# A change to a kernel

A Trainium2 kernel in raw Bass. Each change is traced through the code before it is run; then its result is given, and at the end why.

## The inputs

From the reference program:

~~~python
kernel_name = 'mk_perceiver_d1_seqx_r4_dd0b7d'
~~~

The reference program's inputs, by name, type and shape:

~~~text
x: float32 [16, 64, 256]
ctx_1024: float32 [16, 1601, 256]
L0_xattn_Wq: float32 [256, 512]
L0_xattn_Wk: float32 [256, 512]
L0_xattn_Wv: float32 [256, 512]
L0_xattn_Wo: float32 [512, 256]
L0_xattn_bo: float32 [256]
L0_attn_Wq: float32 [256, 256]
L0_attn_bq: float32 [256]
L0_attn_Wk: float32 [256, 256]
L0_attn_bk: float32 [256]
L0_attn_Wv: float32 [256, 256]
L0_attn_bv: float32 [256]
L0_attn_Wo: float32 [256, 256]
L0_attn_bo: float32 [256]
L0_ffn_w_gate: float32 [1024, 256]
L0_ffn_w_up: float32 [1024, 256]
L0_ffn_w_down: float32 [256, 1024]
~~~

## The kernel

This version passes the check below. Parts that the changes do not touch are left out, as marked.

~~~python
from contextlib import ExitStack
import concourse.bass as bass
from concourse import mybir
F32 = mybir.dt.float32
F32R = mybir.dt.float32r
BF16 = mybir.dt.bfloat16
ACT = mybir.ActivationFunctionType
ALU = mybir.AluOpType
AX = mybir.AxisListType
P = 128
BANK = 512
ROUND = 1.5 * 2.0 ** 23
MASKED = -1e30
def perceiver_layer(nc, a, out):
    NB, S, D = a["x"].shape
    M = a["ctx_nat"].shape[1]
    HID = a["xWq"].shape[1]
    DH = 64
    NH = HID // DH
    SCALE = DH ** -0.5
    KD = D // P
    NJ = NH // 2
    NQ = NH * S
    NT = -(-M // P)
# ... lines 25 to 29 left out
    ROWS = NB * S
# ... lines 31 to 33 left out
    AH, AD = 16, D // 16
    HO = P // AD
    F = a["w_gate"].shape[1]
    FT = F // P
# ... lines 38 to 41 left out
    with ExitStack() as ctx:
# ... lines 43 to 46 left out
        halves = [ctx.enter_context(nc.psum_tensor(name, [P, 4, BANK], F32)) for name in ("low", "high")]
# ... lines 48 to 77 left out
        rinv = sb("rinv", [P, NJ, 2, S])
# ... lines 79 to 87 left out
        xnT, wq = (prob1[:, at:at + KD * n].rearrange("p (k r) -> p k r", k=KD)
                   for at, n in ((RT * D, ROWS), (RT * D + KD * ROWS, HID)))
# ... lines 90 to 95 left out
        causal2 = sb("causal2", [P, 2, S])
        causal = sb("causal", [P, S], BF16)
# ... lines 98 to 113 left out
        def in_prob(half, at, n):
            return (prob0, prob1)[half][:, at:at + 2 * n].rearrange("p (t d) -> p t d", t=2)
        x_a, xn_a = in_prob(1, 0, D), in_prob(1, 2 * D, D)
        at = 4 * D
        q_sb = in_prob(1, at, KD * P).rearrange("p t (o r) -> p t o r", o=KD)
        at += 2 * KD * P
        k2 = in_prob(1, at, 4 * P).rearrange("p t (o b j k) -> p t o b j k", o=KD, b=2, j=2)
        at += 8 * P
        pT = in_prob(1, at, AH * S).rearrange("p t (g r) -> p t g r", g=FT)
        at += 2 * AH * S
        soft = in_prob(1, at, AH * S)
        assert at + 2 * AH * S <= NT * NQ
# ... lines 126 to 129 left out
        cn_hi_f = cn_hi[:, :, :].rearrange("p t d -> p (t d)")
        cn_lo_f = cn_lo[:, :, :].rearrange("p t d -> p (t d)")
        def pair_parts(at, n, w):
            return tuple(f[:, at:at + n * w].rearrange("p (k r) -> p k r", k=n) for f in (cn_hi_f, cn_lo_f))
        h_in = pair_parts(0, NJ, PW)
        xT = pair_parts(NJ * PW, KD, PW)
        oT = pair_parts((NJ + KD) * PW, KD, PW)
        raw_n_f = raw_n[:, :, :, :].rearrange("p a t d -> p (a t d)")
        VC = 2 * AD + 2
        VW = 4 * FT * VC
        v_blk = raw_n_f[:, 0:VW].rearrange("p (t b g c) -> p t b g c", t=2, b=2, g=FT)
        o_sb = raw_n_f[:, VW:VW + 2 * D].rearrange("p (t d) -> p t d", t=2)
        at = VW + 2 * D
        bo2_bc = raw_n_f[:, at:at + D]
        hqT = raw_t[:, :, :, :].rearrange("p a k n -> p a (k n)").bitcast(BF16)[:, :, 0:F]
        a_ps, f_ps = ps[0:4], ps[4:8]
        a_all, f_all = halves
        nmax_a = sb("nmax_a", [P, 2, AH])
        rinv_a = sb("rinv_a", [P, 2, AH])
        stats_p = sb("stats_p", [P, 2, 2, 6])
        mv_p = sb("mv_p", [P, 2, 2, 2])
        var_p = sb("var_p", [P, 2, 2])
        rstd_p = sb("rstd_p", [P, 2, 2])
        spare = sb("spare", [P, 4])
        (amax, aclip, ainv, ascale, a2, c_h, hmax, hraw, habs, hinv, hscale, out_k) = (
            sb(name, [P, 2]) for name in ("amax", "aclip", "ainv", "ascale", "a2", "c_h", "hmax", "hraw", "habs", "hinv",
                                          "hscale", "out_k"))
        wkT = prob0[:, 8 * NQ:8 * NQ + NJ * D].rearrange("p (k n) -> p k n", k=NJ)
        wv = prob0[:, 10 * NQ:10 * NQ + KD * HID].rearrange("p (k n) -> p k n", k=KD)
        ld_x = [sem(f"ld_x{h}") for h in range(2)]
        ld_wq = sem("ld_wq")
        ld_wk = sem("ld_wk")
        ld_w = sem("ld_w")
        ld_t = [sem(f"ld_t{i}") for i in range(2)]
        ld_n = [sem(f"ld_n{i}") for i in range(2)]
        stored = sem("stored")
        ident_ok = sem("ident_ok")
        pads_ok = sem("pads_ok")
        ln_v = sem("ln_v")
        ln_p = sem("ln_p")
        xn_ok = sem("xn_ok")
        xt_ok = sem("xt_ok")
        xt_out = sem("xt_out")
        q_ok = sem("q_ok")
        q_out = sem("q_out")
        qs_hi_ok = sem("qs_hi_ok")
        qs_ok = sem("qs_ok")
        qp_ok = sem("qp_ok")
        qp_hi_ok = sem("qp_hi_ok")
        qp_lo_ok = sem("qp_lo_ok")
        t_hi_ok = sem("t_hi_ok")
        t_lo_ok = sem("t_lo_ok")
        n_hi_ok = sem("n_hi_ok")
        n_lo_ok = sem("n_lo_ok")
        score_ok = sem("score_ok")
        raw_ok = sem("raw_ok")
        bank_free = sem("bank_free")
        top_turned = sem("top_turned")
        row_top_ok = sem("row_top_ok")
        max_ok = sem("max_ok")
        shift_ok = sem("shift_ok")
        exp_ok = sem("exp_ok")
        pt_hi_ok = sem("pt_hi_ok")
        pt_lo_ok = sem("pt_lo_ok")
        pv_ok = sem("pv_ok")
        added = sem("added")
        sum_hi_ok = sem("sum_hi_ok")
        sum_lo_ok = sem("sum_lo_ok")
        sums_ok = sem("sums_ok")
        rinv_ok = sem("rinv_ok")
        acc_hi_ok = sem("acc_hi_ok")
        acc_lo_ok = sem("acc_lo_ok")
        w_hi_ok = sem("w_hi_ok")
        w_lo_ok = sem("w_lo_ok")
        ot_ok = sem("ot_ok")
# ... lines 205 to 211 stand in the diff
            "hinv", "hscale", "out_k", "hround", "ht", "ht_out", "y3", "x3")}
        ld_sq = [sem(f"ld_sq{n}") for n in range(3)]
        ld_f = [sem(f"ld_f{n}") for n in range(3)]
        ld_b = sem("ld_b")
        ld_bo2 = sem("ld_bo2")
        biasq_ok = sem("biasq_ok")
        own2_ok = sem("own2_ok")
        biask_ok = sem("biask_ok")
        sq_hi_ok = sem("sq_hi_ok")
        sq_lo_ok = sem("sq_lo_ok")
        zero_v = sem("zero_v")
        masks_ok = sem("masks_ok")
        sides_ok = sem("sides_ok")
        causal_ok = sem("causal_ok")
        wabs_ok = sem("wabs_ok")
        wsum_ok = sem("wsum_ok")
        wtotal_ok = sem("wtotal_ok")
        wmean_ok = sem("wmean_ok")
        wscale_ok = sem("wscale_ok")
        wclip_ok = sem("wclip_ok")
        wround_ok = sem("wround_ok")
        wq8_ok = sem("wq8_ok")
        hidk_ok = sem("hidk_ok")
        bo_ok = sem("bo_ok")
        def is_last(p):
            return isinstance(p, int) and p == RT // 2 - 1
        PAIRS = NB // 2
        def q_bank(h, j):
            return acc_ps[j] if h == 1 else acc_ps[2 + j % 2]
        def starts(b):
            return isinstance(b, int) and b == 0
        def more_than_one(b):
            return not (isinstance(b, int) and b < 2)
        NF = 2 * KD
        NA = NT - 1
        LEAD = 4
        EVEN = [[("score", 1, t + LEAD, t)] for t in range(9)] + [[("fold", k, h, 9 + 2 * k + h) for h in range(2)]
                                                                   for k in range(KD)] + [
            [("score", 2, 0, 13)], [("score", 2, 1, 14)]]
        ODD = [[("score", 1, 2, 15)], [("score", 1, 3, 16)], [("score", 1, 4, 17)],
               [("score", 1, 5, 18), ("score", 1, 6, 19)], [("score", 1, 7, 20)], [("score", 1, 8, 21)],
               [("score", 1, 9, 22), ("score", 1, 10, 23)], [("score", 1, 11, 24)], [("score", 1, 12, 25)]] + [
            [("score", 2, u, 26 + u)] for u in range(LEAD)]
        USES = 30
        BEFORE = NT + LEAD
        def used(pair, i):
            return pair * USES + (BEFORE + i)
        def bank(i):
            return score_ps[(BEFORE + i) % 2]
        def pieces(par, t, more, last):
            out = []
            for kind, x, y, i in (EVEN, ODD)[par][t]:
                if kind == "fold" and more or kind == "score" and (more or par == 0 and x == 1 and last):
                    out.append((kind, x, y, i))
            return out
        y_first = [ps[0], None, ps[1], None]
        x_first = ps[1]
        last_pair = [b[:, :].rearrange("p (j b r) -> p j b r", j=2, b=2) for b in (acc_ps[1], acc_ps[3])]
        loop_pair = [b[:, :].rearrange("p (j b r) -> p j b r", j=2, b=2) for b in (acc_ps[3], acc_ps[2])]
        block = ctx.enter_context(nc.Block())
        def cols(t):
            return P if t < NT - 1 else LAST
        def home(par, t):
            i = NT * par + t
            return i % 3 if i < 2 * NT - 8 else (i - (2 * NT - 8)) % 4
        @block.sync
        def _(sp):
            def load_t(b, c):
                lo, hi = CH[c]
                sp.dma_start(raw_t[:, c % 2, :, 0:hi - lo],
                             a["ctx_t"][b, :, lo:hi].rearrange("(k p) m -> p k m", p=P)).then_inc(ld_t[c % 2], 16)
            def load_n(b, g):
                lo, hi = GR[g]
                if hi < NT:
                    sp.dma_start(raw_n[:, g % 2, :, :],
# ... lines 287 to 375 left out
        def _(pool):
# ... lines 377 to 392 left out
            def split_p(b, par, t):
                n, at = cols(t), home(par, t)
                pool.wait_ge(pt_hi_ok, b * NT + (t + 1))
                pool.tensor_tensor(pt_lo[0:n, at, :], prob[0:n, par, t, :], pt_hi[0:n, at, :].bitcast(F32),
# ... lines 397 to 405 left out
            def place_q(pair):
                pool.wait_ge(qs_hi_ok, pair + 1)
                pool.tensor_tensor(qs_lo, heads[:, :, bass.ds(pair * 2 * S, 2 * S)], qs_hi.bitcast(F32), ALU.subtract
# ... lines 409 to 428 left out
            for h in range(2):
                here = slice(h * RT // 2, (h + 1) * RT // 2)
# ... lines 431 to 440 left out
            pool.affine_select(out=causal2[:, :, :], in_=causal2[:, :, :], compare_op=ALU.is_ge, fill=MASKED,
                               base=0, pattern=[[-S, 2], [-1, S]], channel_multiplier=1).then_inc(masks_ok, 1)
            pool.affine_select(out=own[:, :], in_=own[:, :], compare_op=ALU.is_ge, fill=0.0,
                               base=0, pattern=[[-AD, HO]], channel_multiplier=1).then_inc(masks_ok, 1)
            pool.wait_ge(masks_ok, 5)
            pool.affine_select(out=own[:, :], in_=own[:, :], compare_op=ALU.is_ge, fill=0.0,
                               base=AD - 1, pattern=[[AD, HO]], channel_multiplier=-1).then_inc(masks_ok, 1)
            pool.wait_ge(xn_ok, RT)
            pool.wait_ge(ld_w, 32)
            pool.tensor_tensor(xs[:, :, :], xs[:, :, :], bo_bc.unsqueeze(1).broadcast_to([P, RT, D]),
                               ALU.add).then_inc(bo_ok, 1)
# ... lines 452 to 465 left out
            for h in range(2):
                pool.memset(v_blk[h * S:(h + 1) * S, :, :, :, 2 * AD + h:2 * AD + h + 1], 1.0).then_inc(zero_v, 1)
# ... lines 468 to 471 left out
            def add_bias(p):
# ... lines 473 to 476 left out
                pool.tensor_tensor(x_f, x_a, bo2_bc.unsqueeze(1).broadcast_to([P, 2, D]), ALU.add
# ... lines 478 to 492 left out
        def _(act):
# ... lines 494 to 533 left out
            def place_q(pair):
                if not starts(pair):
                    act.wait_ge(ot_ok, pair * 2 - 2)
                act.activation(qs_hi, heads[:, :, bass.ds(pair * 2 * S, 2 * S)], ACT.Copy).then_inc(qs_hi_ok, 1)
# ... lines 538 to 546 left out
            def scale_bias():
                act.wait_ge(ld_b, 48)
                act.activation(bias_q[:, :], bias_qkv[:, 0, :], ACT.Copy, scale=AD ** -0.5).then_inc(biasq_ok, 1)
            def batch(b, par, pair, more, last=False):
                more_n = not (last and par == 1)
                for t in range(NT):
                    for kind, x, y, i in pieces(par, t, more, last):
                        if kind == "score":
# ... lines 555 to 645 left out
            def take_qk(p):
                act.wait_ge(T["k_ps"], p + 1)
                for o in range(KD):
                    for j in range(2):
                        act.activation(k2[:, :, o, :, j, :],
                                       a_ps[0][:, o * PW:(o + 1) * PW].rearrange("p (t b s) -> p t b s", t=2, b=2),
                                       ACT.Identity, bias=bias_k2[:, o, j:j + 1], scale=own2[:, j:j + 1]
                                       ).then_inc(T["k2"], 1)
                act.wait_ge(T["q_ps"], p + 1)
                for o in range(KD):
                    act.activation(q_sb[:, :, o, :], a_ps[2][:, o * PW:(o + 1) * PW].rearrange("p (t r) -> p t r", t=2),
                                   ACT.Identity, bias=bias_q[:, o:o + 1], scale=AD ** -0.5).then_inc(T["q_sb"], 1)
            def take_v(p):
                for t in range(2):
                    act.wait_ge(T["v_ps"], p * 2 + (t + 1))
                    for b in range(2):
                        for h in range(2):
                            act.activation(
                                v_blk[h * S:(h + 1) * S, t, b, :, h * AD:(h + 1) * AD],
                                a_ps[2 * t + 1][b * S:(b + 1) * S, 0:D].rearrange("p (g h d) -> p g h d", h=2, d=AD)[:, :, h, :],
                                ACT.Copy).then_inc(T["v_sb"], 1)
# ... lines 667 to 675 left out
            def exp_turn(p):
                for t in range(2):
                    act.wait_ge(T["shifted"], p * 2 + (t + 1))
                    act.activation(soft[:, t, :], soft[:, t, :], ACT.Exp).then_inc(T["exp"], 1)
                for t in range(2):
                    act.wait_ge(T["turned"], p * 2 + (t + 1))
                    act.activation(pT[:, t, :, :].rearrange("p (n g) r -> p n (g r)", n=2),
                                   a_all[:, 2 * t:2 * t + 2, :], ACT.Copy).then_inc(T["turned_out"], 1)
# ... lines 684 to 688 left out
            def split_o(p):
                act.wait_ge(T["ot"], p + 1)
                for k in range(KD):
                    act.activation(oT[0][:, k, :], a_ps[1][:, k * PW:(k + 1) * PW], ACT.Identity,
# ... lines 693 to 698 left out
            def step(pa, pf):
                if pa is not None:
                    if pf is not None:
                        split_x(pa, a_ps[2])
                    take_qk(pa)
                    take_v(pa)
                    if pf is None:
                        split_acc(NB - 1, 1, 1)
                if pa is not None and not is_last(pa):
                    heads_in(pa + 1)
                if pf is None:
                    round_weights(0)
                    round_weights(1)
                if pf is not None:
                    take_gate(pf)
                    square_gate(pf)
                if pa is not None:
                    exp_turn(pa)
                if pf is None:
                    round_weights(2)
                if pa is not None:
                    split_o(pa)
                if pf is not None:
# ... lines 722 to 729 left out
        def _(dve):
# ... lines 731 to 740 left out
            def row_max(b, from_):
                dve.wait_ge(top_turned, b + 1)
                dve.tensor_reduce(row_top[:, :], from_[:, :].rearrange("p (j m) -> p j m", j=NJ), AX.X, ALU.max
# ... lines 744 to 750 left out
            def add_p(b, par, t):
# ... lines 752 to 757 left out
                dve.tensor_tensor(p_sum[0:n, :], prob[0:n, par, 0, :] if t == 1 else p_sum[0:n, :], prob[0:n, par, t, :],
                                  ALU.add).then_inc(added, 1)
# ... lines 760 to 763 left out
            def invert(b, par, from_):
                dve.wait_ge(sums_ok, b + 1)
                dve.reciprocal(rinv[:, :, par, :], from_[:, 0:NJ * S].rearrange("p (j r) -> p j r", j=NJ)
                               ).then_inc(rinv_ok, 1)
            def place_q(pair):
                q = heads[:, :, bass.ds(pair * 2 * S, 2 * S)]
# ... lines 770 to 781 left out
            def take_heads(pair, m, from_):
                dve.wait_ge(ot_ok, pair * 2 + (m + 1))
                dve.wait_ge(rinv_ok, pair * 2 + 2)
                for h in range(2):
                    rows = slice(h * DH, (h + 1) * DH)
                    dve.tensor_tensor(heads[rows, 2 * m:2 * m + 2, bass.ds(pair * 2 * S, 2 * S)]
                                      .rearrange("p j (b q) -> p j b q", b=2),
                                      from_[rows, :, :, h * S:(h + 1) * S], rinv[rows, 2 * m:2 * m + 2, :, :],
# ... lines 790 to 794 left out
            W_SUM_AT = {7: (0, 0), 8: (0, 1), 12: (1, 0), NT + 1: (1, 1), NT + 4: (2, 0), NT + 7: (2, 1)}
            def key_masks():
                dve.wait_ge(masks_ok, 6)
                dve.tensor_reduce(own2[:, :], own[:, :].rearrange("p (a j) -> p j a", j=2), AX.X, ALU.add).then_inc(own2_ok, 1)
                for h in range(2):
                    dve.tensor_copy(causal[h * S:(h + 1) * S, :], causal2[h * S:(h + 1) * S, h, :]).then_inc(causal_ok, 1)
# ... lines 801 to 805 left out
            def statistics(n, stage, p, x):
# ... lines 807 to 814 left out
                dve.tensor_scalar(var_p[:, n, :], mv_p[:, n, :, 1], EPS, None, ALU.add).then_inc(T["var" + stage], 1)
# ... lines 816 to 820 left out
            def add_cross(p, banks=a_ps):
                if not starts(p):
                    dve.wait_ge(T["bias"], p)
                for t in range(2):
                    dve.wait_ge(T["y1"], p * 2 + (t + 1))
                    dve.tensor_tensor(x_a[:, t, :].unsqueeze(1), banks[2 * t][:, 0:D].unsqueeze(1),
                                      xs[:, bass.ds(p * 2 + t, 1), :], ALU.add).then_inc(T["x1"], 1)
# ... lines 828 to 831 left out
            def batch(b, par, pair, more, last=False):
                more_n = not (last and par == 1)
                for t in range(NT):
                    if t == 1 and not starts(b):
                        split_acc(b - 1, 1 - par, 0)
                    for kind, x, y, i in pieces(par, t, more, last):
                        if kind == "score":
# ... lines 839 to 858 left out
                    if last and NT * par + t in W_SUM_AT:
                        n, half = W_SUM_AT[NT * par + t]
                        dve.wait_ge(ld_f[n], 16)
                        dve.tensor_reduce(w_abs[:, n, half:half + 1], w_raw[n][:, half * F:(half + 1) * F], AX.X,
                                          ALU.add, apply_absolute_value=True).then_inc(wabs_ok, 1)
                    if last and par == 0 and t == 4:
                        key_masks()
                    if not more_n:
                        if t == 6:
                            heads_in(0)
                        if t == 8:
                            dve.wait_ge(bo_ok, 1)
                            add_cross(0, y_first)
                            statistics(0, "1", 0, x_a)
                        if t == 10:
                            normalise_rows(0, "1", 0, x_a, xn_a)
                        if t == NT - 1:
                            split_x(0, x_first)
                            dve.wait_ge(wsum_ok, 1)
                            dve.tensor_reduce(w_sum[:, :], score_ps[0][:, 0:6].rearrange("p (n h) -> p n h", h=2),
                                              AX.X, ALU.add).then_inc(wtotal_ok, 1)
                            dve.wait_ge(wtotal_ok, 1)
                            dve.tensor_scalar(w_mean[:, :], w_sum[:, :], 1.0 / (D * F), QEPS, ALU.mult, ALU.max
                                              ).then_inc(wmean_ok, 1)
                            dve.wait_ge(wmean_ok, 1)
                            dve.reciprocal(w_scale[:, :], w_mean[:, :]).then_inc(wscale_ok, 1)
            HR = RT // 2
            for h in range(2):
                rs = range(h * HR, (h + 1) * HR)
                dve.wait_ge(ld_x[h], 16)
                for r in rs:
                    dve.bn_stats(stats[:, r, :], xs[:, r, :]).then_inc(ln_v, 1)
                for r in rs:
                    dve.wait_ge(ln_v, h * (2 * HR + 1) + (r - h * HR + 1))
                    dve.bn_aggr(mv[:, r, :], stats[:, r, :]).then_inc(ln_v, 1)
                dve.wait_ge(ln_v, h * (2 * HR + 1) + 2 * HR)
                dve.tensor_scalar(veps[:, h * HR:(h + 1) * HR], mv[:, h * HR:(h + 1) * HR, 1], EPS, None, ALU.add
                                  ).then_inc(ln_v, 1)
            for h in range(2):
                dve.wait_ge(ln_p, h + 1)
                for r in range(h * HR, (h + 1) * HR):
                    dve.tensor_scalar(xn(r), xs[:, r, :], mv[:, r, 0:1], rstd[:, r:r + 1],
                                      ALU.subtract, ALU.mult).then_inc(xn_ok, 1)
            def split_w(i, w, hi, lo):
                dve.tensor_copy(hi[:, :, :], w).then_inc(w_hi_ok, 1)
                dve.wait_ge(w_hi_ok, i + 1)
                dve.tensor_tensor(lo[:, :, :], w, hi[:, :, :].bitcast(F32), ALU.subtract).then_inc(w_lo_ok, 1)
            dve.wait_ge(ld_wk, 16)
            split_w(0, wkT, wk_hi, wk_lo)
            dve.wait_ge(q_out, NJ)
            place_q(0)
            for k in range(KD):
                for h in range(2):
                    split_qp(0, k, h, acc_ps[2 * k + h]).then_inc(qp_lo_ok, 1)
            dve.wait_ge(ident_ok, 2)
            dve.tensor_copy(ident16[:, :], ident[:, :]).then_inc(ident_ok, 1)
            for u in range(NT):
                take_scores(0, 0, u, 0, u - BEFORE, score_ps[u % 2])
                if u == 2:
                    dve.wait_ge(ld_w, 32)
                    split_w(1, wv, wv_hi, wv_lo)
            row_max(0, move_ps)
            for u in range(LEAD):
                if u < 3:
                    shift(0, 0, u)
                take_scores(1, 1, u, 0, u - LEAD, score_ps[(NT + u) % 2])
            batch(0, 0, 0, True)
            batch(1, 1, 0, True)
            with dve.Fori(0, PAIRS - 2) as i:
                batch(i * 2 + 2, 0, i + 1, True)
                batch(i * 2 + 3, 1, i + 1, True)
            batch(NB - 2, 0, PAIRS - 1, False, True)
            batch(NB - 1, 1, PAIRS - 1, False, True)
            split_sum(NB - 1, 1)
            def weights_q(n):
                dve.wait_ge(wround_ok, n + 1)
                dve.tensor_scalar(w_q8[n], w_raw[n].rearrange("p (n c) -> p n c", n=NJ), ROUND - 1.0, ROUND, ALU.max, ALU.subtract).then_inc(wclip_ok, 1)
                dve.wait_ge(wclip_ok, n + 1)
                dve.tensor_scalar(w_q8[n], w_q8[n], 1.0, None, ALU.min).then_inc(wq8_ok, 1)
# ... lines 938 to 950 stand in the diff
                    sums = a_ps[2 * t][:, 0:FT * VC].rearrange("p (g c) -> p g c", c=VC)
                    dve.reciprocal(rinv_a[:, t, :].rearrange("p (g h) -> p g h", h=2),
                                   sums[:, :, 2 * AD:VC]).then_inc(T["rinv"], 1)
                    dve.wait_ge(T["rinv"], p * 2 + (t + 1))
                    dve.tensor_tensor(
                        o_sb[:, t, :].rearrange("p (g h d) -> p g h d", h=2, d=AD),
                        sums[:, :, 0:2 * AD].rearrange("p g (h d) -> p g h d", h=2),
                        rinv_a[:, t, :].rearrange("p (g h) -> p g h", h=2).unsqueeze(3).broadcast_to([P, FT, 2, AD]),
                        ALU.mult).then_inc(T["o"], 1)
            def split_o(p):
                dve.wait_ge(T["ot_hi"], p * 2 + 2)
                for k in range(KD):
                    dve.scalar_tensor_tensor(out=oT[1][:, k, :], in0=a_ps[1][:, k * PW:(k + 1) * PW],
                                             scalar=bias_qkv[:, 2, k:k + 1], in1=oT[0][:, k, :].bitcast(F32),
                                             op0=ALU.add, op1=ALU.subtract).then_inc(T["ot_lo"], 1)
            def add_attention(p):
                dve.wait_ge(T["bias"], p + 1)
                for t in range(2):
                    dve.wait_ge(T["y2"], p * 2 + (t + 1))
                    dve.tensor_tensor(x_f[:, t, :], a_ps[3 - 2 * t][:, 0:D], x_f[:, t, :], ALU.add).then_inc(T["x2"], 1)
            def take_xq(p):
                for t in range(2):
                    dve.wait_ge(T["xqt"], p * 2 + (t + 1))
                    dve.tensor_scalar(xqT[:, t, :], f_ps[2 * t + 1][:, 0:D], ROUND, None, ALU.subtract
                                      ).then_inc(T["xqt_out"], 1)
            def quantise_x(p):
                for t in range(2):
                    dve.wait_ge(T["xn2"], p * 2 + (t + 1))
                    dve.tensor_reduce(amax[:, t:t + 1], xn_f[:, t, :], AX.X, ALU.max, apply_absolute_value=True
                                      ).then_inc(T["amax"], 1)
                dve.wait_ge(T["amax"], p * 2 + 2)
                dve.tensor_scalar(aclip[:, :], amax[:, :], QEPS, None, ALU.max).then_inc(T["aclip"], 1)
                dve.wait_ge(T["aclip"], p + 1)
                dve.reciprocal(ainv[:, :], aclip[:, :]).then_inc(T["ainv"], 1)
                dve.wait_ge(T["ainv"], p + 1)
                dve.tensor_scalar(ascale[:, :], ainv[:, :], QMAX, None, ALU.mult).then_inc(T["ascale"], 1)
                dve.wait_ge(T["ascale"], p + 1)
                for t in range(2):
                    dve.tensor_scalar(xn_f[:, t, :], xn_f[:, t, :], ascale[:, t:t + 1], ROUND, ALU.mult, ALU.add
                                      ).then_inc(T["xround"], 1)
            def scale_of_hidden(p):
                dve.tensor_tensor(a2[:, :], aclip[:, :], aclip[:, :], ALU.mult).then_inc(T["a2"], 1)
                dve.wait_ge(T["a2"], p + 1)
                dve.scalar_tensor_tensor(out=c_h[:, :], in0=a2[:, :], scalar=hid_k[:, 1:2], in1=aclip[:, :],
                                         op0=ALU.mult, op1=ALU.mult).then_inc(T["c"], 1)
            def hidden(p):
                for t in range(2):
                    dve.wait_ge(T["relu2"], p * 2 + (t + 1))
                    dve.wait_ge(T["up"], p * 2 + (t + 1))
                    dve.tensor_tensor(hid[:, t, :].rearrange("p (o n) -> p o n", o=2), f_all[:, 2 * t:2 * t + 2, :],
                                      relu[:, t, :].rearrange("p (o n) -> p o n", o=2), ALU.mult).then_inc(T["hid"], 1)
                for t in range(2):
                    dve.wait_ge(T["hid"], p * 2 + (t + 1))
                    dve.tensor_reduce(hmax[:, t:t + 1], hid[:, t, :], AX.X, ALU.max, apply_absolute_value=True
                                      ).then_inc(T["hmax"], 1)
            def hidden_scales(p):
                dve.wait_ge(T["hmax"], p * 2 + 2)
                dve.wait_ge(T["c"], p + 1)
                dve.tensor_tensor(hraw[:, :], hmax[:, :], c_h[:, :], ALU.mult).then_inc(T["hraw"], 1)
                dve.wait_ge(T["hraw"], p + 1)
                dve.tensor_scalar(habs[:, :], hraw[:, :], QEPS, None, ALU.max).then_inc(T["habs"], 1)
                dve.wait_ge(T["habs"], p + 1)
                dve.reciprocal(hinv[:, :], habs[:, :]).then_inc(T["hinv"], 1)
                dve.wait_ge(T["hinv"], p + 1)
                dve.scalar_tensor_tensor(out=hscale[:, :], in0=hinv[:, :], scalar=QMAX, in1=c_h[:, :],
                                         op0=ALU.mult, op1=ALU.mult).then_inc(T["hscale"], 1)
                dve.tensor_scalar(out_k[:, :], habs[:, :], hid_k[:, 2:3], None, ALU.mult).then_inc(T["out_k"], 1)
            def add_ffn(p):
                dve.wait_ge(T["out_k"], p + 1)
                dve.wait_ge(T["kept"], p + 1)
                for t in range(2):
                    dve.wait_ge(T["y3"], p * 2 + (t + 1))
                    dve.scalar_tensor_tensor(out=xs[:, bass.ds(p * 2 + t, 1), :], in0=f_ps[2 * t + 1][:, 0:D].unsqueeze(1),
                                             scalar=out_k[:, t:t + 1], in1=xs[:, bass.ds(p * 2 + t, 1), :],
                                             op0=ALU.mult, op1=ALU.add).then_inc(T["x3"], 1)
            def step(pa, pf):
                if pf is not None:
                    normalise_rows(1, "2", pf, x_f, xn_f)
                    quantise_x(pf)
                if pf is not None:
                    take_xq(pf)
                    scale_of_hidden(pf)
                if pa is not None:
                    take_scores_a(pa)
                if pf is None:
# ... lines 1036 to 1041 left out
                if pf is not None:
                    hidden(pf)
                if pa is not None:
                    take_outputs(pa)
                if pf is None:
                    weights_q(1)
                if pf is not None:
                    hidden_scales(pf)
                if pa is not None:
                    split_o(pa)
                if pf is not None:
                    if pa is not None and not is_last(pa):
# ... lines 1054 to 1056 left out
                if pf is None:
                    split_x(pa + 1, a_ps[2])
                if pa is not None:
                    add_attention(pa)
                    statistics(1, "2", pa, x_f)
                    if pf is None:
                        dve.wait_ge(T["heads_lo"], 2)
                        weights_q(2)
                    if pf is not None and not is_last(pa):
                        split_x(pa + 1, a_ps[2])
                if pf is not None:
# ... lines 1068 to 1083 left out
        def _(pe):
            def fold_q(pair, k, banks):
                pe.wait_ge(qs_ok, pair + 1)
                for j in range(NJ):
                    for i, (w, q) in enumerate(((wk_hi, qs_hi), (wk_hi, qs_lo), (wk_lo, qs_hi))):
                        for h in range(2):
                            rows = slice(h * DH, (h + 1) * DH)
                            last = pe.matmul(banks[h][:, j * P:(j + 1) * P], w[rows, j, k * P:(k + 1) * P], q[rows, j, :],
# ... lines 1092 to 1108 left out
            def spread_max(b):
# ... lines 1110 to 1112 left out
                for j in range(NJ):
                    last = pe.transpose(max_ps[:, j * P:(j + 1) * P], row_top[:, j:j + 1].broadcast_to([P, P]), ident[:, :])
# ... lines 1115 to 1128 left out
            def sums(b, par, o):
                pe.wait_ge(sum_lo_ok, b + 1)
                pe.wait_ge(sides_ok, 1)
                for i, s in enumerate((sum_hi, sum_lo)):
                    for h in range(2):
                        last = pe.matmul(o[:, 0:NJ * S], sides[:, h * DH:h * DH + P],
# ... lines 1135 to 1154 left out
            def of_tile(t):
                return slice(t * P, (t + 1) * P)
            def cross_out(p, banks=a_ps):
# ... lines 1158 to 1160 left out
            def turn_x(p, o=a_ps[2]):
# ... lines 1162 to 1167 left out
            def batch(b, par, pair, more, last=False):
                more_n = not (last and par == 1)
                for t in range(NT):
# ... lines 1171 to 1192 left out
                    if t == 2 and not starts(b):
                        pe.wait_ge(acc_lo_ok, b * KD - 1)
                        sums(b - 1, 1 - par, acc_ps[2 - 2 * par])
# ... lines 1196 to 1228 left out
                        last = pe.matmul(q_bank(h, j)[:, :], wq[:, k, j * P:(j + 1) * P],
                                         xnT[:, k, h * BANK:(h + 1) * BANK], start=(k == 0), stop=(k == KD - 1))
                    last.then_inc(q_ok, 1)
            turn_rows(0)
            pe.wait_ge(ld_wq, 16)
            project_q(0, range(NJ))
            pe.wait_ge(w_lo_ok, 1)
            fold_q(0, 0, acc_ps[0:2])
            turn_rows(1)
            pe.wait_ge(q_out, NJ)
            fold_q(0, 1, acc_ps[2:4])
            pe.wait_ge(qp_lo_ok, NF)
            for u in range(NT):
                if u >= 2:
                    pe.wait_ge(bank_free, u - 1)
                scores(0, 0, u, score_ps[u % 2])
            project_q(1, (0, 1))
            pe.wait_ge(bank_free, NT)
            turn_top(0, move_ps)
            project_q(1, (2,))
            spread_max(0)
            project_q(1, (3,))
            for u in range(LEAD):
                pe.wait_ge(bank_free, NT + u - 1)
                scores(1, 1, u, score_ps[(NT + u) % 2])
            batch(0, 0, 0, True)
            batch(1, 1, 0, True)
            with pe.Fori(0, PAIRS - 2) as i:
                batch(i * 2 + 2, 0, i + 1, True)
                batch(i * 2 + 3, 1, i + 1, True)
            batch(NB - 2, 0, PAIRS - 1, False, True)
            batch(NB - 1, 1, PAIRS - 1, False, True)
            def qkv(p):
                pe.wait_ge(T["xt_lo"], p + 1)
                pe.wait_ge(sq_lo_ok, 3)
                for name, bank, (wh, wl) in (("k_ps", 0, AK), ("q_ps", 2, AQ)):
                    if starts(p):
                        pe.wait_ge(wtotal_ok if bank == 0 else sum_lo_ok, 1 if bank == 0 else NB)
                    first = True
                    for o in range(KD):
                        for n, (w, x_t) in enumerate(((wh, xT[0]), (wh, xT[1]), (wl, xT[0]))):
                            for k in range(KD):
                                last = pe.matmul(a_ps[bank][:, o * PW:(o + 1) * PW], w[k][:, o * P:(o + 1) * P],
                                                 x_t[:, k, :], start=first, stop=(n == 2 and k == KD - 1),
                                                 skip_group_check=True)
                                first = False
                    last.then_inc(T[name], 1)
                if starts(p):
                    pe.wait_ge(shift_ok, NB * NT)
                else:
                    pe.wait_ge(T["x2"], p * 2)
                for t in range(2):
                    project(a_ps[2 * t + 1][:, 0:D], xT, AV, KD, of_tile(t)).then_inc(T["v_ps"], 1)
            def turn_xq(p):
                for t in range(2):
                    pe.wait_ge(T["xround"], p * 2 + (t + 1))
                    for k in range(KD):
                        last = pe.transpose(f_ps[2 * t + 1][:, k * P:(k + 1) * P], xn_f[:, t, k * P:(k + 1) * P],
                                            ident[:, :])
                    last.then_inc(T["xqt"], 1)
            def inner(p, m, name, ts=(0, 1)):
                for t in ts:
                    if m == 0:
                        pe.wait_ge(T["xqt_out"], p * 2 + (t + 1))
                    else:
                        pe.wait_ge(T["relu"], p * 2 + (t + 1))
                    for o in range(2):
                        for k in range(KD):
                            last = pe.matmul(f_ps[2 * t + o][:, :], xqT[:, t, k * P:(k + 1) * P],
                                             w_q8[m][:, 2 * k + o, :], start=(k == 0), stop=(k == KD - 1))
                    last.then_inc(T[name], 1)
            def scores_a(p):
                pe.wait_ge(causal_ok, 2)
                pe.wait_ge(T["k2"], p * 4 + 4)
                pe.wait_ge(T["q_sb"], p * 2 + 2)
                pe.wait_ge(T["v_sb"], p * 8 + 8)
# ... lines 1305 to 1322 stand in the diff
                                            soft[:, t, g * P:(g + 1) * P], ident[:, :])
                    last.then_inc(T["turned"], 1)
            def values(p):
                for t in range(2):
                    pe.wait_ge(T["turned_out"], p * 2 + (t + 1))
                    for b in range(2):
                        for g in range(FT):
                            pair = g % KD * 4 + g // KD
                            last = pe.matmul(a_ps[2 * t][b * S:(b + 1) * S, pair * VC:(pair + 1) * VC],
                                             pT[:, t, g, b * S:(b + 1) * S], v_blk[:, t, b, pair, :],
                                             start=(g == 0), stop=True, skip_group_check=True)
                    last.then_inc(T["pv"], 1)
            def turn_o(p):
                pe.wait_ge(T["o"], p * 2 + 2)
                for t in range(2):
                    for k in range(KD):
                        last = pe.transpose(a_ps[1][:, k * PW + t * P:k * PW + (t + 1) * P],
                                            o_sb[:, t, k * P:(k + 1) * P], ident[:, :])
                last.then_inc(T["ot"], 1)
            def attention_out(p):
                pe.wait_ge(T["ot_lo"], p * 2 + 2)
                for t in range(2):
                    project(a_ps[3 - 2 * t][:, 0:D], oT, AO, KD, of_tile(t)).then_inc(T["y2"], 1)
            def turn_hq(p):
                for t in range(2):
                    pe.wait_ge(T["hround"], p * 2 + (t + 1))
                    for g in range(FT):
                        last = pe.transpose(f_ps[2 * t + g // 4][:, g % 4 * P:(g % 4 + 1) * P],
                                            hid[:, t, g * P:(g + 1) * P], ident[:, :])
                    last.then_inc(T["ht"], 1)
            def ffn_out(p):
                for t in range(2):
                    pe.wait_ge(T["ht_out"], p * 2 + (t + 1))
                    for g in range(FT):
                        last = pe.matmul(f_ps[2 * t + 1][:, 0:D], hqT[:, t, g * P:(g + 1) * P],
                                         w_q8[2][:, g // 2, g % 2 * D:(g % 2 + 1) * D], start=(g == 0), stop=(g == FT - 1))
                    last.then_inc(T["y3"], 1)
            def step(pa, pf):
                if pa is not None:
                    qkv(pa)
                if pf is None:
                    pe.wait_ge(acc_lo_ok, NB * KD - 1)
                    sums(NB - 1, 1, acc_ps[2])
                if pf is not None:
                    turn_xq(pf)
                    inner(pf, 0, "gate")
                if pa is not None:
                    scores_a(pa)
                if pf is None:
                    pe.wait_ge(rinv_ok, NB)
# ... lines 1373 to 1383 stand in the diff
                    if pf is None:
                        turn_x(pa + 1)
                    elif not is_last(pa):
                        cross_out(pa + 1)
                if pf is not None:
                    turn_hq(pf)
                if pa is not None:
                    attention_out(pa)
                    if pf is not None and not is_last(pa):
                        turn_x(pa + 1)
                if pf is not None:
                    ffn_out(pf)
            step(0, None)
            pe.wait_ge(wq8_ok, 3)
            pe.wait_ge(heads_ok, PAIRS * 4)
            with pe.Fori(0, RT // 2 - 2) as i:
                step(i + 1, i)
            step(RT // 2 - 1, RT // 2 - 2)
            step(None, RT // 2 - 1)
def kernel(**inputs):
    import numpy as np
    import concourse.bacc as bacc
    from concourse import mybir as _mybir
    from concourse.bass_utils import run_bass_kernel_spmd
    def arr(name):
        return np.asarray(inputs[name])
    laid = {
        "x": arr("x"),
        "ctx_nat": arr("ctx_1024"),
        "ctx_t": arr("ctx_1024").transpose(0, 2, 1),
        "xWq": arr("L0_xattn_Wq"),
        "xWkT": arr("L0_xattn_Wk").T,
        "xWv": arr("L0_xattn_Wv"),
        "xWo": arr("L0_xattn_Wo"),
        "xbo": arr("L0_xattn_bo"),
        "aWqT": arr("L0_attn_Wq").T,
        "aWkT": arr("L0_attn_Wk").T,
        "aWvT": arr("L0_attn_Wv").T,
        "aWoT": arr("L0_attn_Wo").T,
        "aBq": arr("L0_attn_bq").reshape(2, 128).T,
        "aBk": arr("L0_attn_bk").reshape(2, 128).T,
        "aBv": arr("L0_attn_bv").reshape(2, 128).T,
        "aBo": arr("L0_attn_bo"),
        "w_gate": arr("L0_ffn_w_gate").T,
        "w_up": arr("L0_ffn_w_up").T,
        "w_down": arr("L0_ffn_w_down").T,
    }
    nc = bacc.Bacc("TRN2", target_bir_lowering=False, num_devices=1, dynamic_dma_scratch_size=2048)
    arrays, args = {}, {}
    for name, value in laid.items():
        value = np.ascontiguousarray(value)
        arrays[f"in_{name}"] = value
        args[name] = nc.dram_tensor(f"in_{name}", value.shape, _mybir.dt.from_np(value.dtype), kind="ExternalInput").ap()
    out = nc.dram_tensor("out", laid["x"].shape, _mybir.dt.float32, kind="ExternalOutput").ap()
    perceiver_layer(nc, args, out)
    return run_bass_kernel_spmd(nc, [arrays], core_ids=[0]).results[0]["out"]
~~~

## The check

Each version is built for the chip and then run in the instruction-level simulator with its race detector on. The run must end, and the outputs must be finite and agree with the reference within bounds. A version can fail by a data race, a semaphore race, a deadlock, NaN or inf, wrong values, a read of memory that it has not written, or a refusal by the build. The simulator fills memory that was never written with NaN and refuses most reads of bytes that still belong to an earlier tile.

## Change 1, to the kernel above

~~~diff
--- before.py
+++ after.py
@@ -205,7 +205,7 @@
         heads_ok = sem("heads_ok")
         T = {name: sem("t_" + name) for name in (
             "heads_hi", "heads_lo", "y1", "x1", "stats1", "mv1", "var1", "rstd1", "xn1", "xt", "xt_hi", "xt_lo",
-            "k_ps", "q_ps", "v_ps", "k2", "q_sb", "v_sb", "score", "smax", "shifted", "exp",
+            "k_ps", "q_ps", "v_ps", "k2", "q_sb", "v_sb", "half", "score", "smax", "shifted", "exp",
             "turned", "turned_out", "pv", "rinv", "o", "ot", "ot_hi", "ot_lo", "y2", "bias",
             "x2", "kept", "stats2", "mv2", "var2", "rstd2", "xn2", "amax", "aclip", "ainv", "ascale",
             "xround", "xqt", "xqt_out", "gate", "up", "relu", "relu2", "hid", "hmax", "a2", "c", "hraw", "habs",
@@ -938,13 +938,13 @@
             def take_scores_a(p):
                 dve.wait_ge(T["score"], p + 1)
                 for t in range(2):
-                    sums = a_all[:, :, t * 2 * P:(t + 1) * 2 * P].rearrange("p a (h k) -> p a h k", k=S)
-                    dve.tensor_reduce(nmax_a[:, t, :].rearrange("p (a h) -> p a h", a=4), sums, AX.X, ALU.max, negate=True
+                    sums = a_all[:, 2 * t:2 * t + 2, :].rearrange("p n (h k) -> p n h k", k=S)
+                    dve.tensor_reduce(nmax_a[:, t, :].rearrange("p (n h) -> p n h", n=2), sums, AX.X, ALU.max, negate=True
                                       ).then_inc(T["smax"], 1)
                     dve.wait_ge(T["smax"], p * 2 + (t + 1))
-                    dve.tensor_tensor(soft[:, t, :].rearrange("p (a h k) -> p a h k", a=4, k=S), sums,
-                                      nmax_a[:, t, :].rearrange("p (a h) -> p a h", a=4).unsqueeze(3)
-                                      .broadcast_to([P, 4, 4, S]), ALU.add).then_inc(T["shifted"], 1)
+                    dve.tensor_tensor(soft[:, t, :].rearrange("p (n h k) -> p n h k", n=2, k=S), sums,
+                                      nmax_a[:, t, :].rearrange("p (n h) -> p n h", n=2).unsqueeze(3)
+                                      .broadcast_to([P, 2, AH // 2, S]), ALU.add).then_inc(T["shifted"], 1)
             def take_outputs(p):
                 for t in range(2):
                     dve.wait_ge(T["pv"], p * 2 + (t + 1))
@@ -1305,18 +1305,23 @@
                 for a in range(4):
                     pe.matmul(a_ps[a][:, :], ident16[:, :], causal[:, :].unsqueeze(1).broadcast_to([P, HO, S]),
                               start=True, stop=False, skip_group_check=True)
-                for t in range(2):
+                for turn in range(2):
                     for o in range(KD):
                         for b in range(2):
                             for a in range(4):
-                                rows = slice(a * 2 * AD, (a + 1) * 2 * AD)
-                                last = pe.matmul(a_ps[a][b * S:(b + 1) * S, (2 * t + o) * P:(2 * t + o + 1) * P],
+                                t = (a + turn) % 2
+                                rows, at = slice(a * 2 * AD, (a + 1) * 2 * AD), (a % 2 * KD + o) * P
+                                last = pe.matmul(a_ps[2 * t + a // 2][b * S:(b + 1) * S, at:at + P],
                                                  q_sb[rows, t, o, b * S:(b + 1) * S], k2[rows, t, o, b, :, :],
                                                  start=False, stop=True, skip_group_check=True)
+                                if turn == 0 and o == KD - 1 and b == 1:
+                                    last.then_inc(T["half"], 1)
+                    if turn == 0:
+                        pe.wait_ge(T["half"], p * 4 + 4)
                 last.then_inc(T["score"], 1)
             def turn_soft(p, ts):
-                pe.wait_ge(T["shifted"], p * 2 + 2)
                 for t in ts:
+                    pe.wait_ge(T["shifted"], p * 2 + (t + 1))
                     pe.wait_ge(T["exp"], p * 2 + (t + 1))
                     for g in range(FT):
                         last = pe.transpose(a_ps[2 * t + g // 4][:, g % 4 * P:(g % 4 + 1) * P],
@@ -1373,11 +1378,10 @@
                     cross_out(pa + 1, f_ps)
                     for m in range(2):
                         head_outputs(PAIRS - 1, m, last_pair[m])
-                for t in range(2):
-                    if pf is not None:
-                        inner(pf, 1, "up", (t,))
-                    if pa is not None:
-                        turn_soft(pa, (t,))
+                if pf is not None:
+                    inner(pf, 1, "up")
+                if pa is not None:
+                    turn_soft(pa, (0, 1))
                 if pa is not None:
                     values(pa)
                     turn_o(pa)
~~~

### Trace

**Step 1, the hunks.**
- Semaphore list: adds `T["half"]`.
- DVE `take_scores_a`: tile t is read from banks `2t` and `2t+1` of `a_all` rather than from a 256-column slice of all four banks. The views of `nmax_a` and `soft` change from (4,4) to (2,8).
- PE `scores_a`: the outer loop is `turn`, with `t = (a + turn) % 2`. The output is `a_ps[2*t + a//2]` at column `(a%2*KD+o)*P`. Four increments of `half` come in turn 0, then a PE wait.
- PE `turn_soft`: the wait for `shifted` goes from `p*2+2` to `p*2+(t+1)`.
- PE `step`: both "up" products come first, then both `turn_soft` tiles.

**Step 2, shapes.** `AH = 16` and `a_ps[2 * t][:, 0:D]` matches KD = 2, so D = 256 and AD = 16. Two batches of S fill the 128 partitions, so S = 64. `g // 4` with four banks gives FT = 8. The slice `a_all[:, 2*t:2*t+2, :]` is [128, 2, 512], and with k = 64 it becomes [128, 2, 8, 64]. `nmax_a[:, t, :]` with n = 2 is [128, 2, 8], and its broadcast is [P, 2, AH//2 = 8, 64]. `soft[:, t, :]` has AH*S = 1024 elements = 2*8*64. All shapes agree. Each instruction has one PSUM tensor input; the other input is in SBUF. Legal for DVE.

**Step 3, is the head order kept?** Before, head index = a*4 + o*2 + j, since bank a held `(2*t+o)*P` plus j*64. Now bank n = a//2 and column/64 = (a%2*2+o)*2 + j. The index n*8 + (a%2)*4 + o*2 + j equals a*4 + o*2 + j. For a = 3, o = 1, j = 0: 8+4+2 = 14, and before 12+2 = 14. The consumers `turn_soft`, `pT` and `values`, with `pair = g % KD * 4 + g // KD`, see the same layout.

**Step 4, do two row tiles share a bank?** The Trainium skill (PSUM page) says that two TensorE writes from different row tiles of one tiling mode into one bank and quadrant collide. Rows `a*32:(a+1)*32` make four row tiles.
- Turn 0: a=0 has t=0, bank 0, columns 0..255. a=1 has t=1, bank 2, columns 256..511. a=2 has t=0, bank 1, columns 0..255. a=3 has t=1, bank 3, columns 256..511. Four banks are distinct.
- Turn 1: a=0 has bank 2, columns 0..255. a=1 has bank 0, columns 256..511. a=2 has bank 3, columns 0..255. a=3 has bank 1, columns 256..511. Distinct again.

Across the turns each bank changes its row tile. Between them stands `pe.wait_ge(T["half"], p * 4 + 4)`.

**Step 5, does that wait cover all of turn 0?** The increment is on matmuls with `o == KD-1 and b == 1`, once for each a: four per call. At p = 0 the wait is 4; at p = 1 it is 8; for a general p the prior total is 4p and the wait is 4p+4. Every increment must have fired. Each is on its row tile's last matmul of the turn. Matmuls complete in program order by the TensorE page, so b = 0 matmuls are finished too. The increment sits on the matmul itself, a completion signal. All four increments precede the wait on PE's own queue, so it cannot block itself. The only other increments come in the next call, after this wait. No semaphore race.

`last.then_inc(T["score"], 1)` falls on a = 3 of turn 1, which has no `half` increment. One increment per p remains, matching `dve.wait_ge(T["score"], p + 1)`.

**Step 6, the accumulation bits.** The mask matmuls write all of each bank with `start=True`, 8*64 = 512 columns over 128 partitions. They set all bits. Every column of the four banks then gets one `start=False` matmul per partition half: 4 row tiles × 2 tiles × 2 o × 128 columns = 2048 = 4*512. Each score therefore lands once on the mask. The b halves write partitions 0..63 and 64..127, and no later `start=True` comes before the read. Could a mask matmul, which uses all rows, run beside a=1's write to bank 2? It uses the very row groups of a=1, and the mask into bank 3 and a=0 stand between. It was the same kind of full-array to row-tile succession for bank 3 earlier, so nothing new in kind. The Trainium skill ties concurrency to tiles in distinct groups, and a full-row matmul occupies every one.

**Step 7, is each bank free when scores come?** The lines wait for `k2` 4p+4 (bank 0 read), `q_sb` 2p+2 (bank 2 read), and `v_sb` 8p+8 (banks 1 and 3 read). `take_qk` makes four and two increments and `take_v` eight. The masks already wrote all four banks after these waits, so the new placement touches nothing else.

**Step 8, the weakened `shifted` wait.** `turn_soft` for t = 0 writes `a_ps[2*t + g//4]`, banks 0 and 1. It now needs only `shifted` 2p+1. Can DVE still be reading? Its tile-1 reduce and add read `a_all[:, 2:4, :]`, banks 2 and 3. Tile 0's reduce precedes its add through the `smax` wait, and the add's completion gives 2p+1. For t = 1, 2p+2 covers banks 2 and 3. The bank sharing that the old wait guarded no longer exists. For p = 1, the counts are 3 and then 4; two increments per p keep that exact.

**Step 9, `soft` and `pT`.** Transposes read `soft[:, t]` after `exp` p*2+(t+1), while ACT may exponentiate the other tile: disjoint SBUF. ACT's `turned_out` for t reads `a_all[:, 2t:2t+2]` after `turned`; PE meanwhile writes only the other pair. `values` writes `a_ps[2*t]` after `turned_out`, unchanged.

**Step 10, does the reorder block?** PE now waits for `relu` 2pf+2 before the transposes of tile 0. On ACT the order is `take_gate`, `square_gate`, `exp_turn`. Tile 0's transposes already needed an `exp` issued after `take_gate`, so `relu` for tile 1 is no new prerequisite. The body of `take_gate` is left out, but both gate products are issued before `scores_a`. DVE runs `take_scores_a` without "up", and only then `hidden`, which waits for it. PE issues "up" before `values`, so no cycle.

The "up" of t = 1 writes `f_ps[2:4]`, while DVE's `hidden` for t = 0 reads `f_all[:, 0:2, :]`. Disjoint. In step(0, None) no `inner` runs, and in step(None, last) no `turn_soft`: the two guards hold.

**Step 11, semaphore supply.** `T` goes from 66 names to 67. The printed others number well under 100, short of the 256 on the core, of which some are reserved; the left-out ones cannot plausibly close that gap. The symbolic `p * 4 + 4` has the same form as the `k2` wait.

**Step 12, weighing.** The riskiest access is turn 1's write into a bank that another row tile wrote in turn 0. It is closed by `pe.wait_ge(T["half"], p * 4 + 4)` with four completion increments. The second is tile 0's transposes beside DVE's reads of tile 1, closed by the new bank split. Layout, counts and order all hold, so the forecast is a pass.

Verdict before the run: it passes the check (chance of passing: 93 in 100).

### Result

The version passed the check. It also gave the right result on a Trainium2 chip.

## Why change 1 passed

A near version failed with a data race:

~~~text
PsumBankConflict: PSUM bank conflict (core 0): PE WRITE(low) and the earlier PE WRITE(low) both use PSUM bank 2, partitions 0-31, and nothing orders them: the earlier instruction is PE instruction #3351 and engine PE is only synchronized with PE instructions through #3333. PSUM collision: two Tensor Engine matmuls from different row tiles (stationary operands at SBUF partitions 32 and 0, tiling mode 32x64) write the same PSUM bank quadrant (partitions 0-63 and 0-63) without ordering. The PE array runs different row tiles of one tiling mode concurrently; on trn2 this is NRT error 1004 (PSUM_COLLISION) at 4 or more fp32 columns per matmul and silently wrong sums at 1-2 columns.
[cut]
~~~

From that version to this one:

~~~diff
--- before.py
+++ after.py
@@ -206,5 +206,5 @@
         T = {name: sem("t_" + name) for name in (
             "heads_hi", "heads_lo", "y1", "x1", "stats1", "mv1", "var1", "rstd1", "xn1", "xt", "xt_hi", "xt_lo",
-            "k_ps", "q_ps", "v_ps", "k2", "q_sb", "v_sb", "score", "smax", "shifted", "exp",
+            "k_ps", "q_ps", "v_ps", "k2", "q_sb", "v_sb", "half", "score", "smax", "shifted", "exp",
             "turned", "turned_out", "pv", "rinv", "o", "ot", "ot_hi", "ot_lo", "y2", "bias",
             "x2", "kept", "stats2", "mv2", "var2", "rstd2", "xn2", "amax", "aclip", "ainv", "ascale",
@@ -1315,4 +1315,8 @@
                                                  q_sb[rows, t, o, b * S:(b + 1) * S], k2[rows, t, o, b, :, :],
                                                  start=False, stop=True, skip_group_check=True)
+                                if turn == 0 and o == KD - 1 and b == 1:
+                                    last.then_inc(T["half"], 1)
+                    if turn == 0:
+                        pe.wait_ge(T["half"], p * 4 + 4)
                 last.then_inc(T["score"], 1)
             def turn_soft(p, ts):
~~~

The risky place is a bank passing from one row tile to another inside `scores_a`. With `t = (a + turn) % 2` and bank `2 * t + a // 2`, turn 0 gives the four values of `a` four different banks: 0, 2, 1, 3. Turn 1 gives 2, 0, 3, 1. Bank 2 is therefore written first from rows 32..63 (a = 1) and then from rows 0..31 (a = 0).

The near version lacks only the semaphore name `"half"`, the guarded `last.then_inc(T["half"], 1)` and the guarded `pe.wait_ge(T["half"], p * 4 + 4)`. Its message fits this handover: bank 2 of `low`, stationary operands at SBUF partitions 32 and 0, output partitions 0-63, hence b = 0. The columns are disjoint (256..511, then 0..255), but the collision is per bank and quadrant.

The rule comes from the message and from the Trainium skill's PSUM page: queue order does not keep matmuls of different row tiles of one tiling mode apart in one bank and quadrant. The wait does. Each row tile's last turn-0 matmul increments on completion, four per call, and the wait needs all of them. The skill's TensorE page adds that matmuls complete in program order, so the earlier b = 0 ones are covered too.

The lighter `shifted` wait holds because tile t now reads only banks 2t and 2t+1, the pair its transposes overwrite.

The trace in hindsight. Steps 4 and 5 decided it: they found the bank handover between row tiles and counted the four increments against the wait. Step 11 is false where it says "`T` goes from 66 names to 67": the printed lists hold 64 names before and 65 after. Its supply argument does not depend on this, but it also leaned on a guess about left-out lines. Step 10 rests partly on `take_gate`, whose body is left out. The pass settles that the build found enough semaphores and that the run ended. The near version's message confirms the risk of step 4, on bank 2.

To carry over. When small-K matmuls from different row tiles of one tiling mode are rearranged over PSUM banks, list the bank and quadrant of each row tile per pass; where a bank and quadrant change row tile, look for a wait on completion increments that cover every earlier writer, or an explicit drain, since disjoint columns do not help.
